# A change to a kernel

A Trainium2 kernel in raw Bass. Each change is traced through the code before it is run; then its result is given, and at the end why.

## The inputs

From the reference program:

~~~python
kernel_name = 'mk_recurrent_d2_jaxref_r8_cf61c7'
~~~

The reference program's inputs, by name, type and shape:

~~~text
L0_attn_x: float32 [1, 1024, 512]
L0_attn_Wqk_w: float32 [128, 512]
L0_attn_Wqk_b: float32 [128]
L0_attn_Wv_w: float32 [64, 512]
L0_attn_Wv_b: float32 [64]
L0_attn_Wo_w: float32 [512, 64]
L0_attn_Wo_b: float32 [512]
L0_ffn_W_base: float32 [512, 512]
L0_ffn_b_base: float32 [512]
L0_ffn_W_router: float32 [8, 512]
L0_ffn_A: float32 [8, 16, 512]
L0_ffn_B: float32 [8, 512, 16]
L1_attn_Wq: float32 [4096, 512]
L1_attn_Wk: float32 [1024, 512]
L1_attn_Wv: float32 [1024, 512]
L1_attn_Wo: float32 [512, 4096]
L1_attn_q_norm_w: float32 [128]
L1_attn_k_norm_w: float32 [128]
L1_ffn_w_up_codes: int32 [704512]
L1_ffn_w_up_absmax: float32 [11008]
L1_ffn_b_up: float32 [1376]
L1_ffn_w_up_lora_a: float32 [512, 16]
L1_ffn_w_up_lora_b: float32 [16, 1376]
L1_ffn_w_down_codes: int32 [704512]
L1_ffn_w_down_absmax: float32 [11008]
L1_ffn_b_down: float32 [512]
L1_ffn_w_down_lora_a: float32 [1376, 16]
L1_ffn_w_down_lora_b: float32 [16, 512]
~~~

## The kernel

This version passes the check below. Parts that the changes do not touch are left out, as marked.

~~~python
import math
import numpy as np
import concourse.bass as bass
from concourse import mybir
from contextlib import ExitStack
F32 = mybir.dt.float32
F32R = mybir.dt.float32r
I32 = mybir.dt.int32
ALU = mybir.AluOpType
ACT = mybir.ActivationFunctionType
AX = mybir.AxisListType
P = 128
TOK, D = 1024, 512
NT, KT = TOK // P, D // P
# ... lines 15 to 18 left out
FT = -(-FF // P)
# ... lines 20 to 60 left out
DQN = 704
# ... lines 62 to 118 left out
def slot_items(n):
# ... lines 120 to 139 left out
    head(0, "S")
    head(1, "S")
# ... lines 142 to 144 left out
    if j % 2 == 0:
        put("IV", when=s2)
        head(2, "S")
        head(1, "EX", "NR")
        keys(0)
        head(3, "S")
# ... lines 151 to 160 left out
    else:
# ... lines 162 to 164 left out
        head(2, "S")
# ... lines 166 to 170 left out
        head(3, "S")
# ... lines 172 to 236 left out
def _tables():
# ... lines 238 to 245 left out
    for n in range(STEPS):
        for x in slot_items(n):
# ... lines 248 to 256 left out
            elif x[0] == "S":
# ... lines 258 to 312 left out
def program(nc, x, w0, w1, codes, absmax, lora, consts, rows, rel, out):
    with ExitStack() as ctx:
        def sb(name, shape, dt=F32):
            return ctx.enter_context(nc.sbuf_tensor(name, shape, dt))
        def sem(name):
            return ctx.enter_context(nc.semaphore(name))
# ... lines 319 to 322 left out
        G = sb("G", [P, NT * D])
# ... lines 324 to 331 left out
        DQ = sb("DQ", [P, 4, DQN])
# ... lines 333 to 341 left out
        SLC = sb("SLC", [P, 4])
# ... lines 343 to 350 left out
        MS = sb("MS", [P, 5])
# ... lines 352 to 354 left out
        LA = DQ[:, :, :].rearrange("p a n -> p (a n)")
# ... lines 356 to 367 left out
        CODES = DQ[:, 0, :].bitcast(I32)
# ... lines 369 to 372 left out
        S = [ctx.enter_context(nc.psum_tensor(f"S{k}", [P, 1024], F32)) for k in range(2)]
        T = [ctx.enter_context(nc.psum_tensor(f"T{k}", [P, 512], F32)) for k in range(2)]
        VB = ctx.enter_context(nc.psum_tensor("VB", [P, 512], F32))
# ... lines 376 to 419 left out
        v_split = sem("v_split")
        squares0 = sem("squares0")
        k0_inv = sem("k0_inv")
        k0_ready = sem("k0_ready")
        squares = sem("squares")
        inv_ready = sem("inv_ready")
        qk_ready = sem("qk_ready")
        var_ready = sem("var_ready")
        rstd_ready = sem("rstd_ready")
        xn_ready = sem("xn_ready")
        tmp_ready = sem("tmp_ready")
        x1_ready = sem("x1_ready")
        row_ready = sem("row_ready")
        row_exp = sem("row_exp")
        y_ready = sem("y_ready")
        y_tanh = sem("y_tanh")
        gate_done = sem("gate_done")
        line = sem("line")
        line_used = sem("line_used")
        dq_selected = sem("dq_selected")
        dq_scaled = sem("dq_scaled")
        fw_high = sem("fw_high")
        fw_split = sem("fw_split")
        x2_ready = sem("x2_ready")
        pad_set = sem("pad_set")
        lora_zero = sem("lora_zero")
        stack_high = sem("stack_high")
        stack_low = sem("stack_low")
        delta_full = sem("delta_full")
        delta_added = sem("delta_added")
        d_full = sem("d_full")
        y_scaled = sem("y_scaled")
        out_done = sem("out_done")
        v_chain = sem("v_chain")
        p_chain = sem("p_chain")
        v_passed = sem("v_passed")
        p_passed = sem("p_passed")
        block = ctx.enter_context(nc.Block())
        def pb(n, a, lo, hi):
            o = a * 512 if n % 2 == 0 else 2048 + a * 1024
            return PBF[:, o + lo:o + hi]
        def kv(group, off, n):
            return R[:, KTR + off:KTR + off + n] if group % 2 == 0 else K2[:, off:off + n]
        def kvf(group, off, n):
            return kv(group, off, n).bitcast(F32)
        def w1_view(kind, k, base):
            a, n = w1_place(kind, k)
            if kind != "K":
                return r(base + a, n)
            return r(base + k * 1536, 1536).rearrange("p (k n) -> p k n", k=2)[:, :, 512:768]
        def raw_view(kind, q):
            v = RAW[:, q % 2, 0:512]
            return v.rearrange("p (k n) -> p k n", k=2) if kind == "K" else v
        def y_psum(u):
            if u in (4, 5):
# ... lines 475 to 480 stand in the diff
            return tile((FW_HI, FW_LO)[half][j])[:, kt * P:(kt + 1) * P]
        def down_weights(half, j):
            return tile((FW_HI, FW_LO)[half][j])[:, 512:1024]
        def delta_bank(j, down):
            return VB if down and j >= 2 else WB
        def r(off, n, p=P):
            return R[0:p, off:off + n]
        def rf(off, n, p=P):
            return R[0:p, off:off + n].bitcast(F32)
        @block.sync
        def _(sp):
            sp.dma_start(C[:, :], consts).then_inc(in_const, 16)
            for t in range(4):
                sp.dma_start(XS[t], x[t * P:(t + 1) * P, :]).then_inc(in_x[t], 16)
            def raw(q, src, rows_=P):
                if q >= 2:
                    sp.wait_ge(split, q - 1)
                n = src.shape[-1]
                sp.dma_start(RAW[0:rows_, q % 2, 0:n], src).then_inc(in_raw[q % 2], 16)
            for q in range(2):
                src, _, _, n = L0_CHUNKS[q]
                raw(q, w0[:, src:src + n])
            sp.dma_start(ROWS, rows).then_inc(in_rows, 16)
            for t in range(4, NT):
                sp.wait_ge(xn_ready, t - 3)
                sp.dma_start(XS[t % 4], x[t * P:(t + 1) * P, :]).then_inc(in_x[t % 4], 16)
                if t >= 5:
                    src, _, _, n = L0_CHUNKS[t - 3]
                    raw(t - 3, w0[:, src:src + n])
            for q in range(5, NL0):
                src, _, _, n = L0_CHUNKS[q]
                raw(q, w0[:, src:src + n])
            sp.dma_start(REL[:, :], rel).then_inc(out_dq, 16)
            def w1_src(kind, g, group, k):
                rows_ = w1[(2 * g + group) * P:(2 * g + group + 1) * P, :] if isinstance(g, int) \
                    else w1[bass.ds(g * (2 * P) + group * P - 1, P + 1), :][1:P + 1, :] if group \
                    else w1[bass.ds(g * (2 * P), P), :]
                if kind == "K":
                    return rows_[:, k * 1536:(k + 1) * 1536].rearrange("p (k n) -> p k n", k=2)[:, :, 512:768]
                a, n = w1_place(kind, k)
                return rows_[:, a:a + n]
            def w1_load(kind, group, k, q):
                q = QL1 + q
                sp.wait_ge(split, q - 1)
                sp.dma_start(raw_view(kind, q), w1_src(kind, 0, group, k)).then_inc(in_raw[q % 2], 16)
            def w1_first(kind, group, k):
                w1_load(kind, group, k, C_PRO[kind, group, k])
            def w1_next(kind, g, i, k):
                n = i if not isinstance(g, int) else LOOP * g + i
                q = QL1 + AT[n, ("CH", kind, k)]
                group = i // NT + {"Q": 1, "K": 1, "W": 0}[kind]
                sp.wait_ge(split, at(g, i, ("CH", kind, k)) + (QL1 - 1))
                sp.dma_start(raw_view(kind, q), w1_src(kind, g, group, k)).then_inc(in_raw[q % 2], 16)
            sp.wait_ge(pv_done, PV_BASE - 1)
            for t in range(4):
# ... lines 536 to 571 left out
            def slot(g, i):
# ... lines 573 to 615 left out
                if jj == 0 and not (isinstance(g, int) and known == 0):
                    sp.wait_ge(dq_scaled, g * 4 + (i // 4 + 1))
                    sp.dma_start(wd_dram[:, bass.ds(g * (4 * DQN) + (i // 4 - 1) * DQN, DQN)], DQ[:, 1, :])\
                        .then_inc(out_dq, 16)
                if jj == 3:
                    sp.wait_ge(dq_selected, g * 4 + i // 4 + 1)
                    sp.dma_start(DQ[:, 3, :], absmax[bass.ds(g * (4 * P) + i // 4 * P, P), :]).then_inc(in_absmax, 16)
            slots(sp, slot)
            sp.wait_ge(t_full, AT[STEPS - 1, "last"] + 1)
            for tt in range(4):
                sp.dma_start(PBF[:, (8 + tt) * D:(9 + tt) * D], x1_dram[tt * P:(tt + 1) * P, :]).then_inc(in_x1[tt], 16)
# ... lines 627 to 630 left out
            sp.dma_start(wd_dram[:, (NDQ - 1) * DQN:NDQ * DQN], DQ[:, 1, :]).then_inc(out_dq, 16)
# ... lines 632 to 641 left out
            for t in range(NT):
                tt = t % 4
                sp.wait_ge(out_done, t + 1)
                sp.dma_start(out[t * P:(t + 1) * P, :], PBF[:, (8 + tt) * D:(9 + tt) * D]).then_inc(out_y[tt], 16)
# ... lines 646 to 650 left out
            for tt in range(4):
                sp.wait_ge(out_y[tt], 32)
        @block.gpsimd
        def _(pool):
# ... lines 655 to 659 left out
            def rstd(t):
                k = t % 2
                hold(pool, var_ready, t + 1, p_passed)
                ch.link(e.tensor_scalar(VE[:, k:k + 1], MV[:, k, 1:2], 1.0, LN_EPS, ALU.mult, ALU.add))
                e.tensor_tensor(RSTD[:, k:k + 1], VE[:, k:k + 1], C[:, C_EXP:C_EXP + 1], ALU.pow).then_inc(rstd_ready, 1)
            def divide(m, a, L, count, scale):
# ... lines 666 to 668 left out
                e.tensor_scalar(pb(m, a, 0, L), pb(m, a, 0, L), RI[:, k:k + 1], scale,
                                ALU.mult, ALU.mult).then_inc(probs_ready, 1)
            def inverse_rms(g, m, count, n):
                k = m % 2
                hold(pool, squares, count, p_passed)
                ch.link(e.tensor_scalar(SQB[:, k, 0:n], SQ[:, k, 0:n], 1.0 / HD, RMS_EPS, ALU.mult, ALU.add))
                ch.link(e.tensor_tensor(SQC[:, k, 0:n], SQB[:, k, 0:n], C[:, C_EXP:C_EXP + n], ALU.pow))
                e.tensor_tensor(INV[:, k, 0:n], SQC[:, k, 0:n], C[:, bass.ds(g * 5 + C_ISL, n)], ALU.mult)\
                    .then_inc(inv_ready, 1)
            def inverse_k(b):
                hold(pool, squares0, b + 1, p_passed)
                ch.link(e.tensor_scalar(SQK[:, 1, b:b + 1], SQK[:, 0, b:b + 1], 1.0 / HD, RMS_EPS, ALU.mult, ALU.add))
# ... lines 681 to 702 left out
            ch.link(e.tensor_tensor(c1, c1, tri, ALU.mult))
            ch.link(e.tensor_tensor(CMP[:, 0, :], CMP[:, 0, :], CMP[:, 1, :], ALU.add))
            w = CMP[:, 0, :].rearrange("p (n j) -> p n j", j=NEXP)
            h4, h2 = (CMP[:, 1, 0:256].rearrange("p (n j) -> p n j", j=4), CMP[:, 1, 256:384].rearrange("p (n j) -> p n j", j=2))
            ch.link(e.tensor_tensor(h4, w[:, :, 0:4], w[:, :, 4:8], ALU.add))
            ch.link(e.tensor_tensor(h2, h4[:, :, 0:2], h4[:, :, 2:4], ALU.add))
            e.tensor_tensor(RT[:, 5, :].rearrange("p (n j) -> p n j", j=1), h2[:, :, 0:1], h2[:, :, 1:2], ALU.add)\
                .then_inc(ranked, 1)
            hold(pool, combine_ready, 1, p_passed)
            for t in range(NT):
                hn = HN[:, t * P:(t + 1) * P].rearrange("p (n r) -> p n r", r=RANK0)
                weight = RT[:, 7, t * NEXP:(t + 1) * NEXP].unsqueeze(2).to_broadcast([P, NEXP, RANK0])
                e.tensor_tensor(hn, hn, weight, ALU.mult).then_inc(hn_ready, 1)
# ... lines 716 to 725 left out
            def add_bias0(t):
                hold(pool, w_free, W_AT["F", t] + 1, p_passed)
                g = G[:, t * D:(t + 1) * D]
                e.tensor_tensor(g, g, ROWS[:, R_BB:R_BB + D], ALU.add).then_inc(y_ready, 1)
            def gate0(t):
                hold(pool, y_tanh, t + 1, p_passed)
                g = G[:, t * D:(t + 1) * D]
                ch.link(e.tensor_tensor(TMP[t % 2], TMP[t % 2], g, ALU.mult))
                e.tensor_tensor(g, g, TMP[t % 2], ALU.add).then_inc(gate_done, 1)
# ... lines 735 to 749 left out
            for t in range(NT + 1):
                if t < NT:
                    hold(pool, tmp_ready, t + 1, p_passed)
                    hold(pool, in_x[t % 4], 16 * (t // 4 + 3), p_passed)
                    e.tensor_tensor(XS[t % 4], XS[t % 4], TMP[t % 4], ALU.add).then_inc(x1_ready, 1)
# ... lines 755 to 807 left out
            def add_x1(u):
                tt = u % 4
                pool.wait_ge(y_scaled, u + 1)
                hold(pool, in_x1[tt], 16 * (u // 4 + 1), p_passed)
                xx = PBF[:, (8 + tt) * D:(9 + tt) * D]
                e.tensor_tensor(xx, xx, G[:, u * D:(u + 1) * D], ALU.add).then_inc(out_done, 1)
# ... lines 814 to 818 left out
        def _(act):
# ... lines 820 to 832 left out
            def qk_halves(i, blk, bank, done):
                if i >= 2:
                    act.wait_ge(t_free, T_A[("QK",) + (QK_FIRST + QK_THEN)[i - 2]] + 1)
                e.activation(TMP[2 + i % 2], bank[:, :], ACT.Identity, bias=BQ[:, blk:blk + 1],
                             scale=MS[:, 2:3] if blk < 2 else MS[:, 4:5]).then_inc(qk_part, 1)
# ... lines 838 to 857 left out
            def exp0(x, p):
# ... lines 859 to 861 left out
                e.activation(PT0[x % 2][:, p * 1024:(p + 1) * 1024], S[p][:, :], ACT.Exp).then_inc(st_exp, 1)
# ... lines 863 to 868 left out
            def tanh0(t):
                act.wait_ge(y_ready, t + 1)
                if t >= 2:
                    act.wait_ge(gate_done, t - 1)
                e.activation(TMP[t % 2], G[:, t * D:(t + 1) * D], ACT.Tanh, scale=0.5).then_inc(y_tanh, 1)
# ... lines 874 to 878 left out
            for x in range(NBX):
                for it in unit_items(x):
# ... lines 881 to 884 left out
                    elif it[0] == "HN":
                        t = it[1]
                        act.wait_ge(w_full, W_AT["F", t] + 1)
                        e.activation(G[:, t * D:(t + 1) * D], WB[:, :], ACT.Copy).then_inc(w_free, 1)
# ... lines 889 to 928 left out
            def high_q(m, tq, bq):
                act.wait_ge(t_full, tq)
                e.activation(r(QT + m % 2 * 1024, 512), bq[:, :], ACT.Copy, scale=QKW[:, 0:1]).then_inc(t_act, 1)
            def high_k(group, b, tk, bk):
                act.wait_ge(t_full, tk)
                e.activation(kv(group, b * P, P), bk[:, 0:P], ACT.Copy, scale=QKW[:, 1:2]).then_inc(t_act, 1)
            def exp1(m, a, L, count):
                act.wait_ge(s_free, count)
                k = m % 2 * 4 + a
                e.activation(pb(m, a, 0, L), pb(m, a, 0, L), ACT.Exp, scale=-1.0, bias=NM[:, k:k + 1],
# ... lines 939 to 962 left out
            def lines(g, i, part):
                jj = i % 4
                todo = {(1, 0): (0, 1), (1, 1): (2,), (2, 0): (3, 4), (2, 1): (5,), (3, 0): (6,), (3, 1): (7,)}
                for ln in todo.get((jj, part), ()):
# ... lines 967 to 976 left out
                    e.activation(DQ[:, to, :], CODES, ACT.Copy, scale=sc, bias=bi).then_inc(line, 1)
            def slot(g, i):
# ... lines 979 to 981 left out
                for it in slot_items(known):
# ... lines 983 to 988 left out
                                     ACT.Copy).then_inc(t_act, 1)
                    elif it[0] == "EX":
                        exp1(i + 1, it[1], L, at(g, i, ("S", it[1])) + (1 - S_PRO))
                    elif it == "PQ":
                        sum_squares(i + 2, at(g, i, "PQ") + 1, None)
                    elif it == "WO":
                        act.wait_ge(t_act, at(g, i, "WO"))
                        act.sem_inc(t_act, 1)
                    elif it == "PKV":
                        squares_k(i + 2, at(g, i, "PKV") + 1, T[AT[known, "PKV"] % 2])
                    elif it == "QK":
                        high_q(i + 2, at(g, i, "QT") + 1, T[AT[known, "QT"] % 2])
                        if (known, "KT") in AT:
                            high_k(i // NT + 1, i % NT, at(g, i, "KT") + 1, T[AT[known, "KT"] % 2])
                    elif it == "E":
                        act.wait_ge(pv_done, at(g, i, ("PV", block_of(i))) + 1)
                        e.activation(r(OT + i % 2 * 1024, 512), VB[:, :], ACT.Copy).then_inc(ot_high, 1)
                    elif it[0] == "CH":
                        kind, c = it[1], it[2]
                        if c == 0 and kind == "Q":
                            act.wait_ge(t_full, at(g, i, "PKV") + 1)
                        elif c == 0 and kind == "K":
                            act.wait_ge(t_full, at(g, i - 1, "PKV") + 1)
                        elif c == 0:
                            act.wait_ge(t_full, at(g, i - 1, "WO") + 1)
                        act.wait_ge(in_raw[(QL1 + AT[known, it]) % 2], raw_count(g, i, it))
                        e.activation(w1_view(kind, c, W_H), raw_view(kind, QL1 + AT[known, it]), ACT.Copy).then_inc(w_high, 1)
                    elif it[0] == "FA":
                        x = it[1]
                        act.wait_ge(t_full, AT[known, it] + 1)
                        dst, n = (AU, 512) if x == 0 else (AD + (x - 1) * 512, min(512, FT * P - (x - 1) * 512))
                        e.activation(r(dst, n, STACK), T[AT[known, it] % 2][0:STACK, 0:n], ACT.Copy).then_inc(t_act, 1)
                    elif it == "FB":
                        act.wait_ge(in_lora, 16 * 12)
                        e.activation(r(BU, FT * P, STACK), RAWF[0:STACK, 0:FT * P], ACT.Copy).then_inc(stack_high, 1)
                        e.activation(r(BD, D, STACK), VSF[0:STACK, :], ACT.Copy).then_inc(stack_high, 1)
                    elif it[0] == "FH":
                        high_tile(it[1])
                    elif it == "UP":
                        relu(0)
                    elif it == "DA":
                        lines(g, i, 0)
                    elif it == "DB":
                        lines(g, i, 1)
            def high_tile(j):
                act.wait_ge(delta_added, 2 * max(j, FT - 1 if j == FT - 2 else 0) + 2)
                e.activation(tile(FW_HI[j]), STAGE[j % 4], ACT.Copy).then_inc(fw_high, 1)
            def relu(u):
                k, j = up_at(u), u % FT
                act.wait_ge(t_full, k + 1)
                if u >= 2:
                    act.wait_ge(t_free, up_at(u - 2) + 1)
                if u == FT - 1:
                    act.wait_ge(pad_set, 1)
                e.activation(PBF[:, 2048 + u % 2 * 512:2560 + u % 2 * 512], T[k % 2][:, :], ACT.Relu,
                             bias=C[:, C_BUP + j:C_BUP + j + 1]).then_inc(t_act, 1)
# ... lines 1045 to 1052 stand in the diff
            act.sem_inc(t_act, 1)
            high_tile(2)
            for u in range(2 * FT):
                for j in DELTA_AT.get(u, ()):
                    high_tile(j)
                if u == FT - 1:
                    for tt in range(4):
                        tanh1(tt)
                if u + 2 < 2 * FT:
                    relu(u + 2)
            for tt in range(4, NT):
                tanh1(tt)
        @block.vector
        def _(dve):
            e = nc.vector
            ch = Tally(dve, v_chain, v_passed)
            def stats(t, src):
                k = t % 2
                ch.link(e.bn_stats(ST[:, k, :], src))
                e.bn_aggr(MV[:, k, :], ST[:, k, :]).then_inc(var_ready, 1)
            def apply(t, src, slot_):
                k = t % 2
                dve.wait_ge(var_ready, t + 1)
                dve.wait_ge(rstd_ready, t + 1)
                e.tensor_scalar(XN[slot_], src, MV[:, k, 0:1], RSTD[:, k:k + 1], ALU.subtract, ALU.mult)\
                    .then_inc(xn_ready, 1)
            def low_xt(k, t):
                dve.wait_ge(t_act, k + 1)
                e.tensor_tensor(XT[:, 1, :, t * P:(t + 1) * P], T[k % 2][:, :].rearrange("p (k n) -> p k n", k=KT),
                                XT[:, 0, :, t * P:(t + 1) * P].bitcast(F32), ALU.subtract).then_inc(t_free, 1)
            dve.wait_ge(in_const, 16)
            ch.done(e.tensor_scalar(QKW[:, 0:1], C[:, C_QKW:C_QKW + 1], 1.0 / math.sqrt(HD), None, ALU.mult))
            e.memset(CMP[:, 0, 0:8], 0.0).then_inc(dq_scaled, 1)
            ch.done(e.tensor_copy(QKW[:, 1:2], C[:, C_QKW + 1:C_QKW + 2]))
            ch.done(e.tensor_scalar(SLC[:, :], C[:, C_SLOPE:C_SLOPE + 4], -1.0, None, ALU.mult))
            lq, lk = C[:, C_MASK + 1:C_MASK + 2], C[:, C_MASK + 3:C_MASK + 4]
            ch.link(e.tensor_tensor(MS[:, 0:1], lq, lk, ALU.mult))
            ch.done(e.tensor_tensor(MS[:, 1:2], C[:, C_MASK:C_MASK + 1], MS[:, 0:1], ALU.add))
            ch.done(e.tensor_tensor(MS[:, 2:3], lq, MS[:, 0:1], ALU.subtract))
            ch.done(e.tensor_tensor(MS[:, 3:4], C[:, C_MASK + 2:C_MASK + 3], MS[:, 0:1], ALU.add))
            e.tensor_tensor(MS[:, 4:5], lk, MS[:, 0:1], ALU.subtract).then_inc(masks_ready, 1)
            ch.settle()
            dve.wait_ge(masks_ready, 1)
            for blk in range(4):
                b = C[:, C_BQK + blk:C_BQK + blk + 1]
                if blk < 2:
                    e.tensor_tensor(BQ[:, blk:blk + 1], b, MS[:, 2:3], ALU.mult).then_inc(masks_ready, 1)
                else:
                    e.scalar_tensor_tensor(BQ[:, blk:blk + 1], b, MS[:, 4:5], MS[:, 0:1], ALU.mult, ALU.add)\
                        .then_inc(masks_ready, 1)
            ch.done(e.memset(SHF, 0.0))
            for t in range(NT + 2):
                if t < NT:
                    dve.wait_ge(in_x[t % 4], 16 * (t // 4 + 1))
                    if t >= 2:
                        dve.wait_ge(xn_ready, t - 1)
# ... lines 1109 to 1115 left out
            def join_parts(i, blk, nt, done):
# ... lines 1117 to 1119 left out
                e.scalar_tensor_tensor(r(dst, 512), rf(PT + i % 2 * 512, 512), high, TMP[2 + i % 2], ALU.mult, ALU.add)\
# ... lines 1121 to 1124 left out
            def var(t):
# ... lines 1126 to 1128 left out
                e.tensor_tensor(VF[:, t, :, 0:E0], T[k % 2][:, 0:64].rearrange("p (h e) -> p h e", h=H0),
                                ROWS[:, R_BV:R_BV + 64].rearrange("p (h e) -> p h e", h=H0), ALU.add)\
                    .then_inc(t_free, 1)
            def max0(x):
                dve.wait_ge(s_full, x + 1)
                e.tensor_reduce(MX[:, x:x + 1], S[x % 2][:, :], AX.X, ALU.max, negate=True).then_inc(max_done, 1)
# ... lines 1135 to 1155 left out
            ch.done(e.tensor_reduce(RT[:, 3, 8:16], by_e(2), AX.X, ALU.add))
# ... lines 1157 to 1161 left out
            ch.done(e.tensor_tensor(by_e(4), by_e(2), over_e(RT[:, 3, 16:24]), ALU.mult))
# ... lines 1163 to 1197 left out
            def add_shift(u):
# ... lines 1199 to 1201 left out
                e.tensor_tensor(r(q, 512), T[k % 2][:, :], rf(q, 512), ALU.add).then_inc(m_free, 1)
# ... lines 1203 to 1206 left out
            def route():
                dve.wait_ge(ranked, 1)
                ch.link(e.scalar_tensor_tensor(RT[:, 6, :], RT[:, 5, :], 1.5, RT[:, 4, :], ALU.is_lt, ALU.mult))
                ch.link(e.tensor_reduce(RT[:, 3, 24:32], by_e(6), AX.X, ALU.add))
                ch.link(e.reciprocal(RT[:, 3, 32:40], RT[:, 3, 24:32]))
                ch.link(e.tensor_tensor(by_e(7), by_e(6), over_e(RT[:, 3, 32:40]), ALU.mult))
                e.tensor_scalar(RT[:, 7, :], RT[:, 7, :], 2.0, None, ALU.mult).then_inc(combine_ready, 1)
# ... lines 1214 to 1231 left out
            for s in range(OUT_STEPS):
                if s < NT:
# ... lines 1234 to 1242 left out
                    e.scalar_tensor_tensor(on[:, :, 0, :], sums[:, :, 0:E0], -1.0 / math.sqrt(H0 * E0), inv,
                                           ALU.mult, ALU.mult).then_inc(on_ready, 1)
                    e.scalar_tensor_tensor(on[:, :, 1, :], sums[:, :, 0:E0], -1.0 / math.sqrt(H0 * E0), inv,
                                           ALU.mult, ALU.mult).then_inc(t_free, 1)
                if 1 <= s <= NT:
# ... lines 1248 to 1253 left out
                    e.scalar_tensor_tensor(r(o + P, P), rf(o, P), C[:, C_MASK + 3:C_MASK + 4], T[k % 2][:, 0:P],
                                           ALU.mult, ALU.subtract).then_inc(t_free, 1)
                if 2 <= s <= NT + 1:
# ... lines 1257 to 1262 left out
                    e.tensor_tensor(tmp, WB[:, :], ROWS[:, R_BO:R_BO + D], ALU.add).then_inc(w_free, 1)
                    dve.wait_ge(w_free, W_OUT + t + 1)
                    e.scalar_tensor_tensor(tmp, tmp, 0.5, G[:, t * D:(t + 1) * D], ALU.mult, ALU.mult)\
# ... lines 1266 to 1285 left out
            def scale_qk(m, icount, tcopy):
                dve.wait_ge(inv_ready, icount)
                k = m % 2
                q = e.tensor_tensor(QN[:, 0:4 * HD].rearrange("p (a n) -> p a n", a=4),
                                    WB[:, :].rearrange("p (a n) -> p a n", a=4),
                                    INV[:, k, 0:4].unsqueeze(2).to_broadcast([P, 4, HD]), ALU.mult)
                q.then_inc(w_free, 1)
                if tcopy is not None:
                    dve.wait_ge(t_free, tcopy)
                    e.tensor_scalar(QN[:, 4 * HD:5 * HD], QN[:, 4 * HD:5 * HD], INV[:, k, 4:5], None, ALU.mult)\
                        .then_inc(qk_ready, 1)
            def low_q(m, tq, bq):
                o = QT + m % 2 * 1024
                dve.wait_ge(t_act, tq)
                e.scalar_tensor_tensor(r(o + 512, 512), bq[:, :], QKW[:, 0:1], rf(o, 512), ALU.mult, ALU.subtract)\
                    .then_inc(t_free, 1)
            def low_k(group, b, tk, bk):
                dve.wait_ge(t_act, tk)
                e.scalar_tensor_tensor(kv(group, TOK + b * P, P), bk[:, 0:P], QKW[:, 1:2], kvf(group, b * P, P),
                                       ALU.mult, ALU.subtract).then_inc(t_free, 1)
            def bias_max(m, a, L, scount, bank):
                hold(dve, s_full, scount, v_passed)
                k = m % 2 * 4 + a
                e.tensor_tensor_reduce(out=pb(m, a, 0, L), in0=bank[:, 0:L], in1=REL[:, TOK - L:TOK],
                                       scale=SLC[:, a:a + 1], scalar=3.0e38, op0=ALU.add, op1=ALU.min,
# ... lines 1311 to 1315 left out
            def clear_output(k):
                ch.done(e.memset(G[:, k * 1024:(k + 1) * 1024], 0.0))
# ... lines 1318 to 1326 left out
            def scale0(b):
                dve.wait_ge(k0_inv, b + 1)
                ch.settle()
                e.tensor_scalar(KN[b % 2], KN[b % 2], SQK[:, 2, b:b + 1], None, ALU.mult).then_inc(k0_ready, 1)
# ... lines 1331 to 1354 left out
            for a in range(4):
                bias_max(0, a, P, S_PRO + a + 1, S[a % 2])
            def combine(g, i, part):
                jj = i % 4
                chunk = g * 4 + i // 4
                if jj == 0 and part == 0 and not (isinstance(g, int) and LOOP * g + i == 0):
                    dve.wait_ge(in_absmax, chunk * 16)
                    e.tensor_tensor(DQ[:, 1, :], DQ[:, 1, :], DQ[:, 3, :], ALU.mult).then_inc(dq_scaled, 1)
                todo = {(1, 0): (1,), (1, 1): (2,), (2, 0): (3,), (2, 1): (5,), (3, 0): (6,), (3, 1): (7,)}
                for ln in todo.get((jj, part), ()):
# ... lines 1365 to 1368 left out
                    e.tensor_tensor(DQ[:, b, :], DQ[:, b, :], DQ[:, 3, :], op).then_inc(line_used, 1)
                if (jj, part) == (3, 1):
                    ch.link(e.tensor_scalar(CODES, CODES, 8, None, ALU.bitwise_and))
                    hold(dve, line_used, chunk * 6 + 6, v_passed)
                    e.copy_predicated(DQ[:, 1, :], CODES, DQ[:, 2, :]).then_inc(dq_selected, 1)
                    dve.wait_ge(dq_selected, chunk + 1)
            def slot(g, i):
# ... lines 1376 to 1378 left out
                for it in slot_items(known):
                    if it[0] == "S":
                        a = it[1]
                        if i % NT == NT - 1 and a == 0:
                            ch.link(e.tensor_scalar(SLC[:, :], C[:, bass.ds(g * 8 + (C_SLOPE + (i // NT + 1) * 4), 4)],
                                                    -1.0, None, ALU.mult))
# ... lines 1385 to 1387 left out
                        bias_max(i + 1, a, L, at(g, i, it) + 1, S[AT[known, it] % 2])
                    elif it[0] == "T":
                        low_pt(at(g, i, it) + 1, None, T[AT[known, it] % 2], AT[i, ("PV", it[1])])
                    elif it == "WO":
# ... lines 1392 to 1394 left out
                        e.tensor_tensor(G[:, t * D:(t + 1) * D], G[:, t * D:(t + 1) * D],
                                        T[AT[known, "WO"] % 2][:, :], ALU.add).then_inc(t_free, 1)
# ... lines 1397 to 1407 left out
                    elif it == "QK":
                        low_q(i + 2, at(g, i, "QT") + 1, T[AT[known, "QT"] % 2])
                        if (known, "KT") in AT:
                            low_k(i // NT + 1, i % NT, at(g, i, "KT") + 1, T[AT[known, "KT"] % 2])
                    elif it == "E":
                        o = OT + i % 2 * 1024
                        dve.wait_ge(ot_high, n0 + 1 + OT_BASE)
                        e.tensor_tensor(r(o + 512, 512), VB[:, :], rf(o, 512), ALU.subtract).then_inc(ot_low, 1)
                    elif it[0] == "CH":
                        kind, c = it[1], it[2]
                        dve.wait_ge(w_high, at(g, i, it) + (QL1 + 1))
                        e.tensor_tensor(w1_view(kind, c, W_L), raw_view(kind, QL1 + AT[known, it]),
                                        w1_view(kind, c, W_H).bitcast(F32), ALU.subtract).then_inc(split, 1)
                    elif it[0] == "FA":
                        x, k = it[1], AT[known, it]
                        dst, n = (AU, 512) if x == 0 else (AD + (x - 1) * 512, min(512, FT * P - (x - 1) * 512))
                        dve.wait_ge(t_act, k + 1)
                        e.tensor_tensor(R[64:STACK, dst:dst + n], T[k % 2][64:STACK, 0:n],
                                        R[64:STACK, dst:dst + n].bitcast(F32), ALU.subtract).then_inc(t_free, 1)
                    elif it == "FB":
                        dve.wait_ge(stack_high, 2)
                        e.tensor_tensor(R[32:64, BU:BU + FT * P], RAWF[32:64, 0:FT * P],
                                        R[32:64, BU:BU + FT * P].bitcast(F32), ALU.subtract).then_inc(stack_low, 1)
                        e.tensor_tensor(R[32:64, BD:BD + D], VSF[32:64, :], R[32:64, BD:BD + D].bitcast(F32),
                                        ALU.subtract).then_inc(stack_low, 1)
                    elif it[0] == "FU":
                        add_delta(it[1], 0)
                    elif it[0] == "FV":
                        add_delta(it[1], 1)
                    elif it == "UP":
                        split_up(0)
                    elif it == "DA":
                        combine(g, i, 0)
                    elif it == "DB":
                        combine(g, i, 1)
            def add_delta(j, down):
                dve.wait_ge(delta_full, 2 * j + down + 1)
                dve.wait_ge(in_fw[j % 4], 16 * (j // 4 + 1))
                half = STAGE[j % 4][:, down * 512:down * 512 + 512]
                e.tensor_tensor(half, half, delta_bank(j, down)[:, :], ALU.add).then_inc(delta_added, 1)
            def split_up(u):
                k, o = up_at(u), X2 + u % 2 * 1024
                src = PBF[:, 2048 + u % 2 * 512:2560 + u % 2 * 512]
                dve.wait_ge(t_act, k + 1)
                if u - 2 == FT - 1:
                    dve.wait_ge(d_full, 4)
                elif u >= 2:
                    dve.wait_ge(x2_ready, down_count(u - 2))
                ch.link(e.tensor_copy(r(o, 512), src))
                e.tensor_tensor(r(o + 512, 512), src, rf(o, 512), ALU.subtract).then_inc(t_free, 1)
            def gate1(u):
                dve.wait_ge(y_tanh, NT + u + 1)
                y = DQ[:, u % 4, 0:D]
                e.scalar_tensor_tensor(y, y, 1.0, y_psum(u), ALU.add, ALU.mult).then_inc(y_ready, 1)
            def result(u):
# ... lines 1463 to 1468 stand in the diff
            add_delta(2, 1)
            dve.wait_ge(t_full, T_LAST + 1)
            dve.wait_ge(t_free, T_LAST)
            e.tensor_tensor(G[:, 4 * D:5 * D], G[:, 4 * D:5 * D], T[T_LAST % 2][:, :], ALU.add).then_inc(t_free, 1)
            for u in range(2 * FT):
                for j in DELTA_AT.get(u, ()):
                    add_delta(j, 0)
                    add_delta(j, 1)
                if u == 0:
                    dve.wait_ge(in_absmax, NDQ * 16)
                    e.tensor_tensor(DQ[:, 1, :], DQ[:, 1, :], DQ[:, 3, :], ALU.mult).then_inc(dq_scaled, 1)
                if u == FT - 1:
                    for tt in range(4):
                        gate1(tt)
                if u + 2 < 2 * FT:
                    split_up(u + 2)
                if u in (FT - 1, FT):
# ... lines 1486 to 1493 stand in the diff
            def mm3(dst, lh, ll, rh, rl, start, stop):
                e.matmul(dst, lh, rh, start=start, stop=False)
                e.matmul(dst, lh, rl, start=False, stop=False)
                return e.matmul(dst, ll, rh, start=False, stop=stop)
            def xt(half, kt, a, n):
                return XT[:, half, kt, a:a + n]
            def ring(k):
                if isinstance(k, int) and k < 2:
                    return
                pe.wait_ge(t_free, k - 1)
            def transpose_x(k, t, count):
                ring(k)
                pe.wait_ge(xn_ready, count)
                for kt in range(KT):
                    last = e.transpose(T[k % 2][:, kt * P:(kt + 1) * P], XN[t % 4][:, kt * P:(kt + 1) * P], IDENT)
                last.then_inc(t_full, 1)
            pe.wait_ge(in_const, 16)
            for t in range(NT):
                transpose_x(T_LN0 + t, t, t + 1)
            def qk(blk, nt):
                k = T_A["QK", blk, nt]
                ring(k)
                for kt in range(KT):
                    c = kt * 512 + blk * P
                    last = mm3(T[k % 2][:, :], r(WQK_H + c, P), r(WQK_L + c, P), xt(0, kt, nt * 512, 512),
                               xt(1, kt, nt * 512, 512), kt == 0, kt == KT - 1)
                last.then_inc(t_full, 1)
            def var(t):
                k = T_A["VAR", t]
                ring(k)
                for kt in range(KT):
                    c = kt * NVAR
                    last = mm3(T[k % 2][:, 0:NVAR], xt(0, kt, t * P, P), xt(1, kt, t * P, P), r(WVAR_H + c, NVAR),
                               r(WVAR_L + c, NVAR), kt == 0, kt == KT - 1)
                last.then_inc(t_full, 1)
            def rows0(u, h):
                b = h * 32
                return slice(b, b + 32), u % 2 * 1024, u // 2 * 512
            def max0(x):
                qb, h = x // HEADS, x % HEADS
                if x >= 2:
                    pe.wait_ge(max_done, x - 1)
                b = slice(h * 32, h * 32 + 32)
                for c in range(2):
                    last = e.matmul(S[x % 2][:, c * 512:(c + 1) * 512], R[b, QS + qb * P:QS + (qb + 1) * P],
                                    R[b, KS + c * 512:KS + (c + 1) * 512], start=True, stop=True)
                last.then_inc(s_full, 1)
            def base(t, kt):
                if kt == 0 and t:
                    pe.wait_ge(w_free, W_AT["F", t])
                c = kt * 512
                mm3(WB[:, :], xt(0, kt, t * P, P), xt(1, kt, t * P, P), r(WBASE_H + c, D), r(WBASE_L + c, D), kt == 0, False)
            pe.wait_ge(split, W0_QK)
            pe.wait_ge(t_free, NT)
            qk(*QK_FIRST[0])
# ... lines 1549 to 1609 left out
            def keys0(x, p):
# ... lines 1611 to 1617 left out
                for h in (2 * p, 2 * p + 1):
                    b, blk, tok = rows0(u, h)
                    kc, qc = KS + blk + kb * P, QS + blk + tok
                    last = e.matmul(S[p][:, h % 2 * 512:(h % 2 + 1) * 512], R[b, kc:kc + P], R[b, qc:qc + 512],
# ... lines 1622 to 1744 left out
            for a in range(4):
                if a < 2:
                    pe.wait_ge(st_exp, 2 * NBX)
                scores1(0, a, P, a - 1 if a >= 2 else None, T_BASE, S[a % 2])
# ... lines 1749 to 1769 left out
            def slot(g, i):
# ... lines 1771 to 1773 left out
                for it in slot_items(known):
                    if it[0] == "S":
# ... lines 1776 to 1781 left out
                        scores1(i + 1, it[1], L, u - (1 + S_PRO), prev, S[AT[known, it] % 2])
# ... lines 1783 to 1799 left out
                        project_q(block_of(i + 2), at(g, i, "PQ"), lambda kt: at(g, loaded, ("CH", "Q", kt)))
                    elif it == "PKV":
                        project_kv(i % NT, at(g, i, "PKV"), T[AT[known, "PKV"] % 2], at(g, i // NT * NT, ("CH", "K", 1)))
                    elif it == "QK":
                        pe.wait_ge(qk_ready, g * LOOP + i + 3)
                        transpose_q(at(g, i, "QT"), T[AT[known, "QT"] % 2])
                        if block_of(i):
                            values1(g, i, block_of(i) - 1)
                        if (known, "KT") in AT:
                            transpose_k(at(g, i, "KT"), T[AT[known, "KT"] % 2], QN[:, 4 * HD:5 * HD])
                    elif it[0] == "FA":
                        x, k = it[1], at(g, i, it)
                        ring(k)
                        if x == 0:
                            pe.wait_ge(in_lora, 16 * 9)
                        first, n = (0, KT) if x == 0 else (KT + (x - 1) * 4, min(4, FT - (x - 1) * 4))
                        for a in range(n):
                            last = e.transpose(T[k % 2][0:STACK, a * P:(a + 1) * P],
                                               RAWF[:, (first + a) * STACK:(first + a + 1) * STACK], IDENT)
                        last.then_inc(t_full, 1)
                    elif it[0] == "FU":
                        delta_up(it[1])
                    elif it[0] == "FV":
                        delta_down(it[1])
                    elif it == "UP":
                        values1(g, i, block_of(i) - 1)
                        up(0)
                    elif it == "E":
                        if known == STEPS - 2:
                            values1(g, i, block_of(i) - 1)
                        values1(g, i, block_of(i))
            def delta_up(j):
                if j == 0:
                    pe.wait_ge(w_free, W_END)
                    pe.wait_ge(stack_low, 2)
                    pe.wait_ge(t_free, AT[STEPS - 4, ("FA", 3)] + 1)
                else:
                    pe.wait_ge(delta_added, 2 * j - (0 if j <= 2 else 1))
                for kt in range(KT):
                    last = e.matmul(WB[:, kt * P:(kt + 1) * P], r(AU + kt * P, P, STACK), r(BU + j * P, P, STACK),
                                    start=True, stop=True)
                last.then_inc(delta_full, 1)
            def delta_down(j):
                if j == 2:
                    pe.wait_ge(ot_low, STEPS + OT_BASE)
                else:
                    pe.wait_ge(delta_added, 2 * j + 1 if j < 2 else 2 * j)
                e.matmul(delta_bank(j, 1)[:, :], r(AD + j * P, P, STACK), r(BD, D, STACK), start=True, stop=True)\
                    .then_inc(delta_full, 1)
            def up(u):
                k, tg, j = up_at(u), u // FT, u % FT
                if tg == 0:
                    pe.wait_ge(fw_split, j + 1)
                ring(k)
                for kt in range(KT):
# ... lines 1855 to 1866 stand in the diff
                        if tt == 2:
                            pe.wait_ge(y_ready, NT + 2)
                    last = mm3(y_psum(tg * 4 + tt), r(o + tt * P, P), r(o + 512 + tt * P, P), down_weights(0, j),
# ... lines 1870 to 1876 stand in the diff
            up(1)
            delta_down(2)
            output1(0, STEPS, STEPS + OT_BASE, T_LAST, T[T_LAST % 2])
            for u in range(2 * FT):
# ... lines 1881 to 1889 stand in the diff
    a = {k: np.asarray(v) for k, v in inputs.items()}
    def tiles(w):
        k = w.shape[0] // P
        return w.reshape(k, P, -1).transpose(1, 0, 2).reshape(P, -1)
    qk = a["L0_attn_Wqk_w"].reshape(H0, E0, 2, D)
    bqk = a["L0_attn_Wqk_b"].reshape(H0, E0, 2)
    stacked, bias = [], []
    for w in range(2):
        q = np.broadcast_to(qk[:, None, :, w, :], (H0, 4, E0, D)).reshape(2 * P, D)
        stacked.append(q)
        bias.append(np.broadcast_to(bqk[:, None, :, w], (H0, 4, E0)).reshape(2, P))
    w_qk = np.concatenate(stacked).T
    w_var = np.concatenate([a["L0_attn_Wv_w"], a["L0_ffn_A"].reshape(NEXP * RANK0, D), a["L0_ffn_W_router"]])
    w_var = np.pad(w_var, ((0, NVAR - len(w_var)), (0, 0))).T
    w_exp = a["L0_ffn_B"].transpose(0, 2, 1).reshape(P, D)
    w_o = np.broadcast_to(a["L0_attn_Wo_w"].T.reshape(H0, 1, E0, D), (H0, 2, E0, D)).reshape(P, D)
    w0 = np.concatenate([tiles(w_qk), tiles(w_var), tiles(a["L0_ffn_W_base"].T), w_exp, w_o], 1)
    wq = a["L1_attn_Wq"].reshape(HKV, GRP * HD, D)
    wk = a["L1_attn_Wk"].reshape(HKV, HD, D)
    wv = a["L1_attn_Wv"].reshape(HKV, HD, D)
    wo = a["L1_attn_Wo"].T.reshape(HKV, GRP * HD, D)
    w1 = np.concatenate([np.concatenate([tiles(np.concatenate([wq[g], wk[g], wv[g]]).T), tiles(wo[g])], 1)
                         for g in range(HKV)])
    pad = FT * P - FF
    def ff_layout(up, down):
        up = np.pad(up.reshape(FF, D), ((0, pad), (0, 0))).reshape(FT, P, KT, P).transpose(3, 0, 2, 1)
        down = np.pad(down.reshape(D, FF), ((0, 0), (0, pad))).reshape(D, FT, P).transpose(2, 1, 0)
        both = np.concatenate([up.reshape(P, FT, D), down], 2).reshape(P, NDQ, DQN)
        return both.transpose(1, 0, 2).reshape(NDQ * P, DQN)
    codes = ff_layout(a["L1_ffn_w_up_codes"], a["L1_ffn_w_down_codes"])
    absmax = ff_layout(np.repeat(a["L1_ffn_w_up_absmax"], 64), np.repeat(a["L1_ffn_w_down_absmax"], 64))
    def wide(w):
        return np.pad(w, ((0, 0), (0, P - w.shape[1])))
    def tall(w):
        return np.pad(w, ((0, P - w.shape[0]), (0, 0)))
    lora = np.concatenate([
        tiles(wide(a["L1_ffn_w_up_lora_a"])), tall(np.pad(a["L1_ffn_w_up_lora_b"], ((0, 0), (0, pad)))),
        tiles(wide(np.pad(a["L1_ffn_w_down_lora_a"], ((0, pad), (0, 0))))),
        tall(np.concatenate([a["L1_ffn_w_down_lora_b"], a["L1_ffn_b_down"][None, :]]))], 1)
    p = np.arange(P)
    e = np.arange(NEXP)
    tri = np.broadcast_to((e[None, :] < e[:, None]).reshape(1, -1), (P, NEXP * NEXP))
    copy = p % 32 // E0
    low_q, low_k = copy >= 2, copy % 2 == 1
    masks = np.stack([1 - 2 * low_q, low_q, 1 - 2 * low_k, low_k], 1)
    heads = HKV * GRP
    start = 2 ** (-2 ** (-(math.log2(heads) - 3)))
    slopes = np.array([start * start ** i for i in range(heads)], np.float32)
    inverse = np.concatenate([(1.0 / slopes.astype(np.float64)).reshape(HKV, GRP), np.ones((HKV, 1))], 1)
    consts = np.concatenate([
        np.eye(P), tri, masks, np.stack([*bias[0], *bias[1]], 1),
        np.stack([a["L1_attn_q_norm_w"], a["L1_attn_k_norm_w"]], 1),
        np.pad(a["L1_ffn_b_up"], (0, pad)).reshape(FT, P).T,
        np.broadcast_to(slopes, (P, heads)), np.broadcast_to(inverse.reshape(1, -1), (P, HKV * 5)),
        np.broadcast_to([-0.5] * 5 + [-1.0] * 4, (P, 9)),
# ... lines 1945 to 1957 left out
~~~

## The check

Each version is built for the chip and then run in the instruction-level simulator with its race detector on. The run must end, and the outputs must be finite and agree with the reference within bounds. A version can fail by a data race, a semaphore race, a deadlock, NaN or inf, wrong values, a read of memory that it has not written, or a refusal by the build. The simulator fills memory that was never written with NaN and refuses most reads of bytes that still belong to an earlier tile. The race detector takes semaphore waits and drains, with what follows from them, as order. Queue order serves between TensorE's matmuls and transposes, except in the row-tile case below; on another engine it does not order a compute instruction's write after an earlier compute instruction's read, whatever the distance. It also counts as data races, when nothing orders them, two engines on one PSUM bank and 32-partition quadrant, reads included; two matmuls from different row tiles of one tiling mode into one bank and quadrant; and two Pool instructions in which different Q7 cores both read or both write the same 16 partitions, the cores being counted from each operand's start partition. A wait on an engine's compute instruction covers its earlier compute instructions. Most reads of SBUF or PSUM bytes last written under another tensor's name are refused, padding included.

## Change 1, to the kernel above

~~~diff
--- before.py
+++ after.py
@@ -475,6 +475,10 @@
                 return (VB, WB)[u - 4][:, :]
             a = u % 4 if u < 4 else u - 6
             return S[a // 2][:, a % 2 * D:(a % 2 + 1) * D]
+        def tanh_out(u):
+            if u < 4:
+                return DQ[:, u, 0:D]
+            return S[1][:, u % 2 * D:(u % 2 + 1) * D] if u < 6 else T[u % 2][:, :]
         def tile(block):
             return R[:, block * 1024:(block + 1) * 1024] if block < 21 else K2[:, (block - 21) * 1024:(block - 20) * 1024]
         def up_weights(half, j, kt):
@@ -1045,8 +1049,8 @@
             def tanh1(u):
                 act.wait_ge(d_full, u + 1)
                 if u >= 4:
-                    act.wait_ge(y_scaled, u - 3)
-                e.activation(DQ[:, u % 4, 0:D], y_psum(u), ACT.Tanh, scale=0.5).then_inc(y_tanh, 1)
+                    act.wait_ge(y_ready, NT + 4)
+                e.activation(tanh_out(u), y_psum(u), ACT.Tanh, scale=0.5).then_inc(y_tanh, 1)
             slots(act, slot)
             relu(1)
             act.wait_ge(t_act, T_LAST)
@@ -1463,6 +1467,16 @@
                 dve.wait_ge(y_ready, NT + u + 1)
                 g = G[:, u * D:(u + 1) * D]
                 e.scalar_tensor_tensor(g, DQ[:, u % 4, 0:D], 0.5, g, ALU.mult, ALU.mult).then_inc(y_scaled, 1)
+            def weigh(u):
+                dve.wait_ge(d_full, u + 1)
+                dve.wait_ge(y_scaled, u - 3)
+                e.scalar_tensor_tensor(DQ[:, u % 4, 0:D], y_psum(u), 0.5, G[:, u * D:(u + 1) * D], ALU.mult, ALU.mult)\
+                    .then_inc(y_ready, 1)
+            def gated(u):
+                dve.wait_ge(y_tanh, NT + u + 1)
+                dve.wait_ge(y_ready, NT + u + 1)
+                e.scalar_tensor_tensor(G[:, u * D:(u + 1) * D], tanh_out(u), 1.0, DQ[:, u % 4, 0:D], ALU.add, ALU.mult)\
+                    .then_inc(y_scaled, 1)
             slots(dve, slot)
             add_delta(2, 0)
             split_up(1)
@@ -1486,8 +1500,8 @@
                     for tt in (0, 1) if u == FT - 1 else (2, 3):
                         result(tt)
             for u in range(4, 8):
-                gate1(u)
-                result(u)
+                weigh(u)
+                gated(u)
         @block.tensor
         def _(pe):
             e = nc.tensor
@@ -1855,12 +1869,12 @@
                     last = mm3(T[k % 2][:, :], up_weights(0, j, kt), up_weights(1, j, kt), xt(0, kt, tg * 512, 512),
                                xt(1, kt, tg * 512, 512), kt == 0, kt == KT - 1)
                 last.then_inc(t_full, 1)
-            def down(u):
+            def down(u, tiles=range(4)):
                 tg, j, o = u // FT, u % FT, X2 + u % 2 * 1024
                 pe.wait_ge(t_free, up_at(u) + 1)
                 if u == 0:
                     pe.wait_ge(s_free, S_END - S_PRO)
-                for tt in range(4):
+                for tt in tiles:
                     if tg and j == 0:
                         if tt == 0:
                             pe.wait_ge(delta_added, 2 * FT)
@@ -1870,7 +1884,7 @@
                                down_weights(1, j), j == 0, j == FT - 1)
                     if j == FT - 1:
                         last.then_inc(d_full, 1)
-                if j < FT - 1:
+                if j < FT - 1 and u < 2 * FT - 2:
                     last.then_inc(x2_ready, 1)
             slots(pe, slot)
             delta_up(2)
@@ -1881,9 +1895,14 @@
                 for j in DELTA_AT.get(u, ()):
                     delta_up(j)
                     delta_down(j)
-                down(u)
+                if u < 2 * FT - 2:
+                    down(u)
                 if u + 2 < 2 * FT:
                     up(u + 2)
+            down(2 * FT - 2, (0, 1, 2))
+            down(2 * FT - 1, (0, 1, 2))
+            down(2 * FT - 2, (3,))
+            down(2 * FT - 1, (3,))
 def kernel(**inputs):
     import concourse.bacc as bacc
     from concourse.bass_utils import run_bass_kernel_spmd
~~~

### Trace

1. The diff, hunk by hunk.
   - `tanh_out(u)`: `DQ[:, u, 0:D]` for u<4, `S[1]` low or high half for u=4,5, `T[0]` or `T[1]` for u=6,7.
   - `tanh1(u)`, ScalarE: for u>=4 the wait becomes `y_ready >= NT + 4` in place of `y_scaled`. The output goes to `tanh_out(u)`, and the input is still `y_psum(u)`.
   - New VectorE helpers. `weigh(u)` reads `y_psum(u)` and `G` and writes `DQ[:, u % 4]`. `gated(u)` reads `tanh_out(u)` and `DQ`, and writes `G`.
   - The VectorE tail for u=4..7 calls `weigh` and `gated` in place of `gate1` and `result`.
   - `down(u, tiles=range(4))` loops over the given tiles, and `x2_ready` is incremented only for u < 2*FT-2.
   - The TensorE tail computes the last two down steps as tiles 0,1,2 twice, then tile 3 twice.

2. Constants: TOK=1024 and P=128, so NT=8. Each `S[k]` is [P,1024] F32, 4 KiB per partition, which is two 2 KiB banks. `T[k]`, `VB` and `WB` hold 512 F32, one bank each. `y_psum(4)`=VB, `y_psum(5)`=WB. For u=6 and 7, a=0 and 1, so these are the low and high banks of `S[0]`.

3. Are the moved tanh outputs safe to write? `tanh_out(4)` and `tanh_out(5)` are the banks of `S[1]`, which held y_psum(2) and y_psum(3). Their last VectorE readers are `gate1(2)` and `gate1(3)`, each ending in `.then_inc(y_ready, 1)`. Layer 0 leaves y_ready at 8 and the four gate1 calls bring it to 12. `act.wait_ge(y_ready, NT + 4)` asks for 12, so gate1(3) has finished, and gate1(3) itself waited for ScalarE's tanh1(3). TensorE's second-group tiles go to VB, WB and S[0], not S[1]. This closes.

4. Are T[0] and T[1] free for u=6,7? Their last users are the `up` matmuls of 2*FT-2 and 2*FT-1 and the `relu` reads. Relu increments t_act, `split_up` waits on it and raises t_free, `down` waits `t_free >= up_at(u) + 1`, and its result gives d_full. tanh1(6) waits d_full>=7. By the printed order `down(2 * FT - 1, (0, 1, 2))` precedes the seventh increment, so both relus are covered. `split_up` reads PBF, not T. Writes are F32 and legal for ScalarE.

5. Does the split tail change the order of d_full? The first call has j=FT-2 and increments nothing. The second has j=FT-1 and increments for tt=0,1,2, giving 5, 6, 7. The single-tile calls give 8 at tt=3. This matches `d_full >= u + 1` for u=4..7. The stationary and moving halves of the two steps lie in X2 slots of different parity, so both stay resident. The groups interleave across different banks, so one start flag cannot clear another's bits.

6. Could a missing x2_ready starve a wait? The greatest split_up is u=2*FT-1, which waits `down_count(u - 2)` for down step 2*FT-3, still below 2*FT-2 and still counted. The skipped step 2*FT-2 would be awaited only by split_up(2*FT), which is not issued. The last `up` is issued in the loop at u=2*FT-3, before the tail. No cycle appears.

7. Does `weigh(4)` overwrite DQ in use? It waits `y_scaled >= 1`, and result(0), which read DQ slot 0, made that increment. For u=5,6,7 the waits are 2, 3, 4, matched by result(1), result(2), result(3). G block 4 was last written by VectorE with `.then_inc(t_free, 1)`; the later VectorE waits on y_ready and y_scaled for its own instructions cover that earlier write. `weigh` has one PSUM input, and so has `gated`. These points close.

8. Do weigh and gated order with each other? weigh(4) raises y_ready to 13, and gated(4) waits y_tanh>=13 and y_ready>=13 before reading DQ and T/S data and before overwriting G, which weigh read. gated raises y_scaled to 5, and Pool's `add_x1(4)` waits 5. This closes.

9. What orders `weigh(u)` against `tanh1(u)`, which read the same PSUM bank? ScalarE: `act.wait_ge(d_full, u + 1)`, `act.wait_ge(y_ready, NT + 4)`, then `e.activation(tanh_out(u), y_psum(u), ...)`. VectorE: `dve.wait_ge(d_full, u + 1)`, `dve.wait_ge(y_scaled, u - 3)`, then `e.scalar_tensor_tensor(DQ[:, u % 4, 0:D], y_psum(u), 0.5, ...)`.
   - At u=4 both read all 128 partitions of VB. ScalarE needs d_full 5 and y_ready 12; VectorE needs d_full 5 and y_scaled 1.
   - Is tanh1(4) before weigh(4)? That needs a VectorE wait on y_tanh 13. The first such wait is in gated(4), after weigh(4).
   - Is weigh(4) before tanh1(4)? That needs ScalarE to wait for y_ready 13, but it asks for 12, which gate1(3) already supplied.
   - No other path exists: results 0 to 3 depend only on the first four tanhs, and d_full comes from TensorE before both.

10. Is the overlap real, and does it count? Both engines are released by the same d_full increment, the y_ready and y_scaled values being met during earlier down steps. The two 512-column reads therefore start together. The Trainium skill's page "PSUM — Partial Sum Buffer" states that ScalarE-read with VectorE-read on one bank and quadrant raises `PSUM_COLLISION` and mostly returns wrong data. The check counts reads of one bank by two engines as a race. The old gate1(4) waited for y_tanh 13 before touching VB, so the hazard is new.

11. The other trips: u=5 on WB has d_full 6 on both sides, with y_scaled 2 against y_ready 12. At u=7 the pair is d_full 8 for both on the high bank of S[0], with y_scaled 4. gated(u-1) precedes weigh(u) and covers only tanh1(u-1). The same lack of order holds on every trip.

12. Weighing: buffer reuse, counts, the split tail and operand legality all close on the printed lines. The unordered ScalarE and VectorE reads of VB, WB and the S[0] banks do not close, and they exist whatever the schedule. The forecast is a data race report, first at tanh1(4) against weigh(4) on VB.

Verdict before the run: it fails with a data race (chance of passing: 4 in 100).

### Result

The version failed with a data race.

~~~text
PsumBankConflict: PSUM bank conflict (core 0): DVE READ(VB) and the earlier Activation READ(VB) both use PSUM bank 6, partitions 0-31, and nothing orders them: the earlier instruction is Activation instruction #1523 and engine DVE is only synchronized with Activation instructions through #1522.
Prior Instruction I-5759 : ACT Activation wait:S[y_ready]>=12 out=[dt.float32@S1_set:[[1024, 128], [1, 512]]] in=[dt.float32@VB_set:[[512, 128], [1, 512]], 0, 0.5, 0] func=ActivationFunctionType.Tanh  update:S[y_tanh]++1
Current Instruction I-9359 : DVE TensorScalarPtr wait:S[y_scaled]>=1 out=[dt.float32@DQ_set:[[2816, 128], [1, 512]]] in=[dt.float32@VB_set:[[512, 128], [1, 512]], 0.5, dt.float32@G_set+2048:[[4096, 128], [1, 512]]] op0=AluOpType.mult reverse0=False op1=AluOpType.mult reverse1=False apply_transpose=False is_tensor_scalar_addr=False is_scalar_tensor_tensor=True is_tensor_tensor_scan=False negate_second_output=False  update:S[y_ready]++1
~~~

## Trying a fix

Step 9 found this fault. Activation #1523 is `tanh1(4)`, waiting only `y_ready` 12; the DVE line is `weigh(4)`, waiting `y_scaled` 1; bank 6 is VB. DVE's knowledge stops at #1522, so `weigh` must wait for `y_tanh`, for every u from 4 to 7.

~~~diff
--- before.py
+++ after.py
@@ -1469,5 +1469,5 @@
                 e.scalar_tensor_tensor(g, DQ[:, u % 4, 0:D], 0.5, g, ALU.mult, ALU.mult).then_inc(y_scaled, 1)
             def weigh(u):
-                dve.wait_ge(d_full, u + 1)
+                dve.wait_ge(y_tanh, NT + u + 1)
                 dve.wait_ge(y_scaled, u - 3)
                 e.scalar_tensor_tensor(DQ[:, u % 4, 0:D], y_psum(u), 0.5, G[:, u * D:(u + 1) * D], ALU.mult, ALU.mult)\
~~~

The count `NT + u + 1` is reached by `tanh1(u)` itself, so its read of the bank ends before `weigh(u)` reads; the dropped `d_full` order still arrives through that tanh. No cycle forms: `tanh1(u)` needs only `d_full` and `y_ready` 12, both supplied before `weigh(4)`. Neighbouring trips use other banks. The remaining risk is a second fault in the split TensorE tail or in lines left out, which weighs little. Chance of passing: 90 in 100.

The patched version passed the check.

The pass confirms that waiting for the tanh orders both reads on trips 4 to 7, in the simulator; the patched version was not run on a chip. The patch cures the fault, giving up only a `weigh(u)` that could start before its tanh ends. The cause's "must wait for `y_tanh`" is too strong: `tanh1(u)` could instead wait for `y_ready` at `NT + u + 1`, letting `weigh(u)` read first; that was not run. The try's "waiting only `y_ready` 12" leaves out the wait for `d_full` 5, which both engines had. Its "both supplied before `weigh(4)`" holds for `y_ready` 12 but not for `d_full` 6 to 8, which may come later; no cycle forms because the TensorE steps that raise `d_full` wait for no `weigh`.

## Why change 1 failed

Two engines must not access one PSUM bank and quadrant together, reads included: the check's text says so, and so does the Trainium skill's page "PSUM — Partial Sum Buffer". Wherever the reads overlap on a chip, they raise `PSUM_COLLISION` and mostly return wrong data. Before the change `gate1(u)` waited for `y_tanh` at `NT + u + 1` ahead of its bank read; the change left that wait to `gated(u)`, after `weigh(u)`.

The trace in hindsight. The forecast of the trace was right, and by the real cause; step 9 decided it.

Step 5 is false in one detail: "The stationary and moving halves of the two steps lie in X2 slots". Only the stationary operand's high and low halves lie at `X2 + u % 2 * 1024`; the moving operand is `down_weights(0, j)` and `down_weights(1, j)`, in `R` or `K2` tiles. The finding does not rest on it.

Step 6 rested on `down_count` and step 4 on `up_at`, whose bodies are not printed, so step 12's "close on the printed lines" says too much. The pass of the patched version, which leaves the split tail and the tanh outputs as they were, bears out the conclusions of steps 3 to 8 for the simulator.

To carry over. When a change lets a second engine access a PSUM bank and quadrant, reads included and whatever the columns, check that waits, direct or through other engines, order the two accesses; a shared wait on the producing matmul leaves two reads of one bank and quadrant free to collide.
